# A change to a kernel

A Trainium2 kernel in raw Bass. Each change is traced through the code before it is run; then its result is given, and at the end why.

## The inputs

From the reference program:

~~~python
kernel_name = 'mk_macaron_d1_jaxref_r8_f661d2'
_drawn_inputs = setup_inputs
def setup_inputs(seed: int=0):
    np.random.seed(seed)
    _w = jnp.asarray
    def _L0_attn_setup():
        import jax, jax.numpy as jnp
        import numpy as np
        W_SEG = 256
        R = 4
        H = 16
        key = jax.random.key(seed)
        k0, k1, k2 = jax.random.split(key, 3)
        B, S, Hid = (2, 1024, 128)
        X = jax.random.normal(k0, (B, S, Hid), dtype=jnp.float32)
        Wq = jax.random.normal(k1, (Hid, Hid), dtype=jnp.float32) * 0.02
        bq = jnp.zeros((Hid,), jnp.float32)
        Wkv = jax.random.normal(k2, (Hid, 2 * Hid), dtype=jnp.float32) * 0.02
        bkv = jnp.zeros((2 * Hid,), jnp.float32)
        return {'X': X, 'Wq': Wq, 'bq': bq, 'Wkv': Wkv, 'bkv': bkv}
    _L0_attn_in = _L0_attn_setup()
    def _L0_ffn_setup():
        import jax, jax.numpy as jnp
        import numpy as np
        B, S, D, H, E = (4, 256, 128, 512, 8)
        key = jax.random.key(seed)
        ks = jax.random.split(key, 8)
        s_d = 1.0 / np.sqrt(D)
        s_h = 1.0 / np.sqrt(H)
        return {'x': jax.random.normal(ks[0], (B, S, D), dtype=jnp.float32), 'gate_w': jax.random.uniform(ks[1], (E, D), jnp.float32, -s_d, s_d), 'gate_b': jax.random.uniform(ks[2], (E,), jnp.float32, -s_d, s_d), 'w1': jax.random.uniform(ks[3], (E, H, D), jnp.float32, -s_d, s_d), 'b1': jax.random.uniform(ks[4], (E, H), jnp.float32, -s_d, s_d), 'w2': jax.random.uniform(ks[5], (E, D, H), jnp.float32, -s_h, s_h), 'b2': jax.random.uniform(ks[6], (E, D), jnp.float32, -s_h, s_h)}
    _L0_ffn_in = _L0_ffn_setup()
    _d = {'L0_attn_X': _L0_attn_in['X'], 'L0_attn_Wq': _L0_attn_in['Wq'], 'L0_attn_bq': _L0_attn_in['bq'], 'L0_attn_Wkv': _L0_attn_in['Wkv'], 'L0_attn_bkv': _L0_attn_in['bkv'], 'L0_ffn_gate_w': _L0_ffn_in['gate_w'], 'L0_ffn_gate_b': _L0_ffn_in['gate_b'], 'L0_ffn_w1': _L0_ffn_in['w1'], 'L0_ffn_b1': _L0_ffn_in['b1'], 'L0_ffn_w2': _L0_ffn_in['w2'], 'L0_ffn_b2': _L0_ffn_in['b2']}
    _x0 = _d['L0_attn_X']
    _d['L0_attn_X'] = jax.random.normal(jax.random.fold_in(jax.random.key(seed), 1), (32, 256, 128), dtype=_x0.dtype)
    del _x0
    return _d
def setup_inputs(seed=0):
    import zlib
    import numpy as np
    out = dict(_drawn_inputs(seed))
    spreads = {'L0_attn_bq': (0.0, 0.8), 'L0_attn_bkv': (0.0, 0.1)}
    factors = {'L0_attn_Wq': 8.0, 'L0_attn_Wkv': 2.919}
    for name, (base, spread) in spreads.items():
        noise = np.random.default_rng([zlib.crc32(name.encode()), seed]).standard_normal(out[name].shape)
        drawn = base * np.exp(spread * noise) if base else spread * noise
        out[name] = jnp.asarray(drawn.astype(out[name].dtype))
    for name, factor in factors.items():
        out[name] = (out[name] * factor).astype(out[name].dtype)
    return out
~~~

## The kernel

This version passes the check below. Parts that the changes do not touch are left out, as marked.

~~~python
from contextlib import ExitStack
import numpy as np
import concourse.bass as bass
from concourse import mybir
ALU = mybir.AluOpType
ACT = mybir.ActivationFunctionType
AX = mybir.AxisListType
ENGINE = mybir.EngineType
F32 = mybir.dt.float32
BF16 = mybir.dt.bfloat16
I32 = mybir.dt.int32
U32 = mybir.dt.uint32
P = 128
HEADS, HEAD_DIM, R = 16, 8, 4
CLASS_HEADS = HEADS // R
CLASS_CH = CLASS_HEADS * HEAD_DIM
ROWS = CLASS_HEADS // 2
PAIR = 2 * (HEAD_DIM + 1)
TOKENS_MAX = 8192
REGION = TOKENS_MAX // P + 1
SLOTS_MAX = 40
C_IDENT, C_TRI, C_IOTA, C_LOWER, C_HEAD, C_SLOT, C_REGION, C_EXPERT, C_END = (
# ... lines 23 to 36 left out
def macaron_kernel(nc, x, w_qkv, b_qkv, gate_w, gate_b, w1, b1, w2, b2, consts, out):
    TOKENS, D = x.shape
    E = gate_w.shape[1]
    HID = w1.shape[2]
    HC = HID // P
    CHUNKS = TOKENS // (P * R)
    TILES = TOKENS // P
    groups = {(0, 0): (0, 2), (0, 1): (2, 4), (0, 2): (6, 6), (0, 3): (12, 4),
              (1, 0): (0, 4), (1, 1): (4, 4), (1, 2): (8, 4), (1, 3): (12, 4)}
    phases = list(groups)
    phase_no = {k: i for i, k in enumerate(phases)}
    LAST = 3
    QUAD, QUADS = 4, 10
    RING = QUAD * QUADS
    WORK = TILES + E - 1
    SLOTS = -(-WORK // QUAD) * QUAD
    spans = {}
    for f in range(2):
        at = 0
# ... lines 56 to 61 left out
    def table_slots(k):
        return -(-spans[k][1] // QUAD) * QUAD - spans[k][0]
    W = D + 8
    C_MEAN, C_RSTD, C_TOKEN = D, D + 1, D + 7
    STATS = 6
    OUT_W = D + STATS
    NOBODY = 1 << 20
    PACK = HID + HC + D
    WEIGHT_SLOTS = 6
    HC_ACT = 3
    SEQ = P // 2
    EPS = 1e-5
    SCALE = float(1.0 / np.sqrt(HEAD_DIM))
    QKV = 3 * CLASS_CH
    TG_MAX = max(chunks for _, chunks in groups.values()) * R
    sorted_rows = nc.dram_tensor("sorted_rows", ((1 + E * REGION) * P, W), F32, kind="Internal").ap()
    sorted_tiles = sorted_rows.rearrange("(n p) w -> n p w", p=P)
    x1 = nc.dram_tensor("x1", (TOKENS, OUT_W), F32, kind="Internal").ap()
    x_chunks = x.rearrange("(c p r) d -> p c r d", p=P, r=R)
    x1_chunks = x1.rearrange("(c p r) d -> p c r d", p=P, r=R)
    norms = {**{("ffn0", at): chunks for (f, _), (at, chunks) in groups.items() if f == 0},
             ("attn", 0): 2, ("attn", 2): CHUNKS - 2,
             **{("ffn1", at): chunks for (f, _), (at, chunks) in groups.items() if f == 1}}
    norm_no = {step: i for i, step in enumerate(norms)}
    TN_MAX = max(norms.values()) * R
    STEPS = range(-3, CHUNKS + 2)
    stream = [("ffn0", c) for c in range(CHUNKS)]
    for j in STEPS:
        stream += [("attn", j + 3)] * (j + 3 < CHUNKS) + [("ffn1", j - 2)] * (0 <= j - 2)
    stream_no = {step: n for n, step in enumerate(stream)}
    def stream_bank(n):
        return n % 2 if stream[n][0] == "ffn0" else 0
# ... lines 94 to 100 left out
        for row, tile in zip(final, outs[ahead:ahead + len(final)]):
# ... lines 102 to 104 left out
    RANK_TILE = 14
    def number(f, i):
        return f * WORK + i
    def ring(f, i):
        return (f * SLOTS + i) % RING
    def quad_of(f, i):
        return (f * SLOTS + i) // QUAD % QUADS
# ... lines 112 to 119 left out
    with ExitStack() as ctx:
        def sb(name, shape, dt=F32):
            return ctx.enter_context(nc.sbuf_tensor(name, shape, dt))
        def sem(name):
            return ctx.enter_context(nc.semaphore(name))
        bank = [ctx.enter_context(nc.psum_tensor(f"bank{i}", [P, 512], F32)) for i in range(8)]
        cst = sb("cst", [P, C_END])
        ident = cst[:, C_IDENT:C_IDENT + P]
        expert_iota = cst[:, C_IOTA:C_IOTA + E]
# ... lines 129 to 141 left out
        wqkv_sb = sb("wqkv_sb", [P, R, QKV])
        bqkv_sb = sb("bqkv_sb", [P, R, QKV])
        gate_c = sb("gate_c", [P, E])
        wqkv_c = sb("wqkv_c", [P, R, QKV])
        x_sb = sb("x_sb", [P, CHUNKS * R, W])
        token_no = x_sb[:].bitcast(I32)[:, :, C_TOKEN]
        filler = sb("filler", [P, W])
# ... lines 149 to 151 left out
        rstd_a = sb("rstd_a", [P, CHUNKS * R])
# ... lines 153 to 158 left out
        std = sb("std", [P, TN_MAX])
        xc_T = sb("xc_T", [P, 2, R, P])
        raw = sb("raw", [P, TG_MAX, E])
        logits = sb("logits", [P, TG_MAX, E])
        top = sb("top", [P, TG_MAX])
        hit = sb("hit", [P, TG_MAX, E])
        first = sb("first", [P, TG_MAX])
# ... lines 166 to 174 left out
        before = sb("before", [P, E + 1])
# ... lines 176 to 194 left out
        V_SLOTS = 3
        qkv = sb("qkv", [P, R, QKV])
        qk = sb("qk", [P, 2, R, CLASS_CH])
        q_by_class = sb("q_by_class", [P, R, P])
        k_by_head = sb("k_by_head", [P, CLASS_HEADS, P])
        v_pairs = sb("v_pairs", [P, V_SLOTS, R, ROWS, 2, PAIR])
        row_max = sb("row_max", [P, R * CLASS_HEADS])
        probs = sb("probs", [P, 2, R, CLASS_HEADS * SEQ])
        probsT = sb("probsT", [P, R * ROWS, P])
        inv_sum = sb("inv_sum", [P, R * CLASS_HEADS])
        attended = sb("attended", [P, R * CLASS_HEADS, HEAD_DIM])
        consts_loaded, weights_loaded = sem("consts_loaded"), sem("weights_loaded")
        x_loaded = [sem(f"x_loaded{c}") for c in range(CHUNKS)]
        pack_loaded, w2_loaded = sem("pack_loaded"), sem("w2_loaded")
        average_made, eps_made = sem("average_made"), sem("eps_made")
        means_done, centred = sem("means_done"), sem("centred")
        numbered = sem("numbered")
        fillers_made, fillers_stored = sem("fillers_made"), sem("fillers_stored")
        blocks_cleared = sem("blocks_cleared")
        v_done = sem("v_done")
        var_ready, std_ready, rstd_ready = sem("var_ready"), sem("std_ready"), sem("rstd_ready")
        xc_done, xc_copied = sem("xc_done"), sem("xc_copied")
        logits_done, logits_taken = sem("logits_done"), sem("logits_taken")
        onehot_ready, ranks_done = sem("onehot_ready"), sem("ranks_done")
        routed, tabled = sem("routed"), sem("tabled")
# ... lines 220 to 227 left out
        qkv_done, qkv_scaled, qk_ready, v_ready = sem("qkv_done"), sem("qkv_scaled"), sem("qk_ready"), sem("v_ready")
        qkT_done, q_ready, k_ready = sem("qkT_done"), sem("q_ready"), sem("k_ready")
        scores_done, shifted, exp_done = sem("scores_done"), sem("shifted"), sem("exp_done")
        probsT_done, probsT_copied = sem("probsT_done"), sem("probsT_copied")
        ctx_done, ctx_used, x2_ready = sem("ctx_done"), sem("ctx_used"), sem("x2_ready")
        block = ctx.enter_context(nc.Block())
        def logits_bank(k):
            return 2 + k[1] % 2 if k[0] == 0 else 3
        def ranks_of(k):
            n = (groups[k][1] * R + 1) * E
            if k[0] == 0:
                return bank[6 + k[1] % 2][:, 0:n]
            if k[1] == LAST:
                return bank[7][:, 0:n]
            at = groups[k][1] * R * E
            return bank[3][:, at:at + n]
        def wait_landed(eng, q):
            for m in (q - 1, q):
                if m >= 0:
                    eng.wait_ge(landed[m % 2], 16 * (m // 2 + 1))
# ... lines 248 to 253 left out
        def _(sp):
# ... lines 255 to 257 left out
            sp.dma_start(w_pack[:, :, HID:HID + HC], b1.rearrange("p (e c) -> p e c", c=HC)).then_inc(pack_loaded, 16)
            sp.dma_start(w_pack[:, :, HID + HC:PACK], b2.partition_broadcast(P)).then_inc(pack_loaded, 16)
            sp.dma_start(w2_sb[:], w2).then_inc(w2_loaded, 16)
            sp.wait_ge(fillers_made, 2)
            sp.dma_start(sorted_tiles[0], filler[:]).then_inc(fillers_stored, 16)
            sp.wait_ge(fillers_stored, 16)
            sp.wait_ge(pack_loaded, 48)
# ... lines 265 to 316 left out
        def _(pool):
# ... lines 318 to 321 left out
            nc.gpsimd.memset(x_sb[:, :, D:C_TOKEN], 0.0).then_inc(numbered, 1)
            nc.gpsimd.memset(filler[:, 0:C_TOKEN], 0.0).then_inc(fillers_made, 1)
            nc.gpsimd.iota(filler_no, [[0, 1]], base=NOBODY, channel_multiplier=0).then_inc(fillers_made, 1)
            nc.gpsimd.memset(q_by_class[:], 0.0).then_inc(blocks_cleared, 1)
            nc.gpsimd.memset(v_pairs[:], 0.0).then_inc(blocks_cleared, 1)
            pool.wait_ge(blocks_cleared, 2)
            for h in range(2):
# ... lines 329 to 355 left out
        def _(act):
# ... lines 357 to 361 left out
            def deviation(step):
                act.wait_ge(var_ready, norm_no[step] + 1)
                n = norms[step] * R
                nc.scalar.activation(std[:, 0:n], var[:, 0:n], ACT.Sqrt, bias=eps[:]).then_inc(std_ready, 1)
            def copy_chunk(use, c):
                n = stream_no[use, c]
                act.wait_ge(xc_done, n + 1)
                nc.scalar.activation(xc_T[:, n % 2, :, :], bank[stream_bank(n)][:, :], ACT.Copy).then_inc(xc_copied, 1)
# ... lines 370 to 390 left out
            def attention_step(j):
                if 0 <= j + 2 < CHUNKS:
                    n = j + 2
                    act.wait_ge(qkv_done, n + 1)
                    if n >= 1:
                        act.wait_ge(v_ready, n)
                    for r in range(R):
                        i = n * R + r
                        last = nc.scalar.activation(qkv[:, r, :], bank[1][:, r * QKV:(r + 1) * QKV], ACT.Copy,
                                                    scale=rstd_a[:, i:i + 1])
                    last.then_inc(qkv_scaled, 1)
                if j + 3 < CHUNKS:
                    copy_chunk("attn", j + 3)
                if 0 <= j < CHUNKS:
                    for s in range(2):
                        act.wait_ge(probsT_done, 2 * j + s + 1)
                        nc.scalar.activation(probsT[:, 4 * s:4 * s + 4, :], bank[6 + s][:, :],
                                             ACT.Copy).then_inc(probsT_copied, 1)
                if 0 <= j - 2:
                    copy_chunk("ffn1", j - 2)
                if 0 <= j + 2 < CHUNKS:
                    act.wait_ge(qkT_done, j + 3)
                    for r in range(R):
                        s = slice(r * CLASS_CH, (r + 1) * CLASS_CH)
                        last = nc.scalar.activation(q_by_class[s, r, :], bank[2][s, 0:P], ACT.Copy)
                    last.then_inc(q_ready, 1)
                    for h in range(CLASS_HEADS):
                        last = nc.scalar.activation(k_by_head[:, h, :], bank[2][:, P:2 * P], ACT.Copy,
                                                    scale=head_mask[:, h:h + 1])
                    last.then_inc(k_ready, 1)
                if 0 <= j + 1 < CHUNKS:
                    for s in range(2):
                        act.wait_ge(shifted, 2 * (j + 1) + s + 1)
                        part = probs[:, (j + 1) % 2, 2 * s:2 * s + 2, :]
                        nc.scalar.activation(part, part, ACT.Exp, scale=SCALE).then_inc(exp_done, 1)
# ... lines 426 to 433 left out
            act.wait_ge(blocks_cleared, 2 + 2 * V_SLOTS)
            copy_chunk("attn", 0)
            deviation(("attn", 0))
            deviation(("attn", 2))
            for j in STEPS:
                if j > STEPS[0]:
                    attention_step(j)
                for g in range(LAST):
                    at, chunks = groups[1, g]
                    if j == at + chunks + 1:
                        deviation(("ffn1", at))
            experts(1, {0: lambda: deviation(("ffn1", groups[1, LAST][0]))})
        @block.vector
        def _(dve):
            count = [0]
            def done(ins):
                count[0] += 1
                return ins.then_inc(v_done, 1)
            def own():
                dve.wait_ge(v_done, count[0])
# ... lines 454 to 456 left out
            def centre():
                dve.wait_ge(means_done, 1)
                nc.vector.tensor_tensor(gate_c[:], gate_sb[:], bank[4][:, 0:E], ALU.subtract).then_inc(centred, 1)
                nc.vector.tensor_tensor(wqkv_c[:].rearrange("p r n -> p (r n)"),
                                        wqkv_sb[:].rearrange("p r n -> p (r n)"), bank[5][:, 0:R * QKV],
                                        ALU.subtract).then_inc(centred, 1)
            def moments(use, c):
                for i in range(c * R, (c + 1) * R):
                    done(nc.vector.bn_stats(stats[use][:, i, :], x_sb[:, i, 0:D]))
            def variance(step):
# ... lines 467 to 485 left out
            def invert(step):
                use, at = step
                n = norms[step] * R
                dve.wait_ge(std_ready, norm_no[step] + 1)
                nc.vector.reciprocal(rstd[use][:, at * R:at * R + n], std[:, 0:n]).then_inc(rstd_ready, 1)
                dve.wait_ge(rstd_ready, norm_no[step] + 1)
            def per_expert(ap, w):
                return ap.unsqueeze(1).to_broadcast([P, w, ap.shape[1]])
            def per_token(ap, w=E):
                return ap.unsqueeze(2).to_broadcast([P, ap.shape[1], w])
            def logits_of(k):
                n = groups[k][1] * R
                return bank[logits_bank(k)][:, 0:n * E].rearrange("p (t e) -> p t e", e=E)
            def take_logits(k):
                n = groups[k][1] * R
                dve.wait_ge(logits_done, sum(groups[k]) + k[0] * CHUNKS)
                done(nc.vector.tensor_copy(raw[:, 0:n], logits_of(k)))
                own()
                dve.sem_inc(logits_taken, 1)
            def pick(k, taken=False):
# ... lines 506 to 614 left out
            def whole(steps):
                for _ in steps:
                    pass
# ... lines 618 to 671 left out
            def attention_step(j):
# ... lines 673 to 690 left out
                if 0 <= j - 1 < CHUNKS:
                    n = j - 1
                    dve.wait_ge(ctx_done, n + 1)
                    got = bank[6][:, 0:R * ROWS * PAIR].rearrange("p (w d) -> p w d", d=HEAD_DIM + 1)
                    done(nc.vector.reciprocal(inv_sum[:], got[:, :, HEAD_DIM]))
                    own()
                    nc.vector.tensor_tensor(attended[:], got[:, :, 0:HEAD_DIM],
                                            inv_sum[:].unsqueeze(2).to_broadcast([P, R * CLASS_HEADS, HEAD_DIM]),
                                            ALU.mult).then_inc(ctx_used, 1)
                    dve.wait_ge(ctx_used, n + 1)
                    chunk = x_sb[:, n * R:(n + 1) * R, :]
                    mine = bass.AP(chunk.tensor, chunk.offset,
                                   [chunk.ap[0], [W + HEAD_DIM, R], [R * HEAD_DIM, CLASS_HEADS], [1, HEAD_DIM]])
                    nc.vector.tensor_tensor(mine, mine, attended[:].rearrange("p (r h) d -> p r h d", r=R),
                                            ALU.add).then_inc(x2_ready, 1)
                    dve.wait_ge(x2_ready, n + 1)
                    moments("ffn1", n)
                if 0 <= j + 1 < CHUNKS:
                    n = j + 1
                    for s in range(2):
                        dve.wait_ge(scores_done, 2 * n + s + 1)
                        sc = bank[4 + s][:, :].rearrange("p (h q) -> p h q", q=SEQ)
                        m = row_max[:, 8 * s:8 * s + 8]
                        done(nc.vector.tensor_reduce(m, sc, AX.X, ALU.max))
                        own()
                        nc.vector.tensor_tensor(
                            probs[:, n % 2, 2 * s:2 * s + 2, :].rearrange("p r (h q) -> p (r h) q", q=SEQ), sc,
                            m.unsqueeze(2).to_broadcast([P, 8, SEQ]), ALU.subtract).then_inc(shifted, 1)
            def first_moments(lo, hi):
                for c in range(lo, hi):
                    dve.wait_ge(x_loaded[c], 16)
                    moments("ffn0", c)
# ... lines 723 to 749 left out
            whole(list_tiles((0, 3)))
            dve.wait_ge(pack_loaded, 48)
            experts(0, {})
            for c in range(2):
                dve.wait_ge(x_loaded[c], 32)
            variance(("attn", 0))
            invert(("attn", 0))
            for c in range(2, CHUNKS):
                dve.wait_ge(x_loaded[c], 32)
            variance(("attn", 2))
            invert(("attn", 2))
            dve.wait_ge(blocks_cleared, 2 + 2 * V_SLOTS)
            for j in STEPS:
                attention_step(j)
                for g in range(LAST):
                    at, chunks = groups[1, g]
                    seen = at + chunks
                    if j == seen:
                        variance(("ffn1", at))
                    if j == seen + 1:
                        invert(("ffn1", at))
                    if j == seen + 2:
                        whole(pick((1, g)))
                    if j == seen + 4:
                        whole(place_rows((1, g)))
                        if (1, g) in spans and g < LAST - 1:
                            whole(list_tiles((1, g)))
            last = (1, LAST)
            variance(("ffn1", groups[last][0]))
            take_logits(last)
# ... lines 780 to 791 left out
        def _(pe):
            def transpose_chunk(use, c):
                n = stream_no[use, c]
                if use == "ffn1":
                    pe.wait_ge(x2_ready, c + 1)
                else:
                    pe.wait_ge(x_loaded[c], 16 if use == "ffn0" else 32)
                depth = 2 if use == "ffn0" else 1
                if n >= depth:
                    pe.wait_ge(xc_copied, n + 1 - depth)
                for r in range(R):
                    last = nc.tensor.transpose(bank[stream_bank(n)][:, r * P:(r + 1) * P], x_sb[:, c * R + r, 0:D],
                                               ident)
                last.then_inc(xc_done, 1)
            def gate(f, c):
                n = stream_no[f"ffn{f}", c]
                k = next(k for k in phases if k[0] == f and groups[k][0] <= c < sum(groups[k]))
                pe.wait_ge(xc_copied, n + 1)
                for r in range(R):
                    t = (c - groups[k][0]) * R + r
                    last = nc.tensor.matmul(bank[logits_bank(k)][:, t * E:(t + 1) * E], xc_T[:, n % 2, r, :], gate_c[:],
                                            start=True, stop=True)
                last.then_inc(logits_done, 1)
            def rank(k):
                n = groups[k][1] * R
                at = ranks_of(k)
                pe.wait_ge(onehot_ready, phase_no[k] + 1)
                for t in range(n):
                    later = at[:, (t + 1) * E:(n + 1) * E].rearrange("p (t e) -> p t e", e=E)
                    last = nc.tensor.matmul(later, ones[:], onehot[:, t:t + 1, :].to_broadcast([P, n - t, E]),
                                            start=(t == 0), stop=(t == n - 1), skip_group_check=True)
                    if t == 0:
                        nc.tensor.matmul(at[:, 0:n * E], tri[:], onehot[:, 0:n].rearrange("p t e -> p (t e)"),
                                         start=False, stop=False, skip_group_check=True)
                last.then_inc(ranks_done, 1)
# ... lines 827 to 869 left out
                        chores[i]()
                output(WORK - 1, of_quad[(WORK - 1) % QUAD])
            def attention_step(j):
                if 0 <= j + 2 < CHUNKS:
                    n = j + 2
                    m = stream_no["attn", n]
                    pe.wait_ge(xc_copied, m + 1)
                    if n >= 1:
                        pe.wait_ge(qkv_scaled, n)
                    for r in range(R):
                        last = nc.tensor.matmul(bank[1][:, r * QKV:(r + 1) * QKV], xc_T[:, m % 2, r, :],
                                                wqkv_c[:, r, :], start=True, stop=True)
                    last.then_inc(qkv_done, 1)
                if 0 <= j + 1 < CHUNKS:
                    n = j + 1
                    pe.wait_ge(q_ready, n + 1)
                    pe.wait_ge(k_ready, n + 1)
                    for r in range(R):
                        if n >= 1 and r % 2 == 0:
                            pe.wait_ge(shifted, 2 * n - 1 + r // 2)
                        for b in range(2):
                            s = slice(b * SEQ, (b + 1) * SEQ)
                            last = nc.tensor.matmul(bank[4 + r // 2][s, (r % 2) * 256:(r % 2) * 256 + 256],
                                                    q_by_class[:, r, s], k_by_head[:, :, s], start=True, stop=True)
                        if r % 2:
                            last.then_inc(scores_done, 1)
                if j + 3 < CHUNKS:
                    transpose_chunk("attn", j + 3)
                if 0 <= j < CHUNKS:
# ... lines 899 to 904 left out
                            last = nc.tensor.transpose(bank[6 + s][:, u * P:(u + 1) * P],
                                                       probs[:, j % 2, r, w * P:(w + 1) * P], ident)
                        last.then_inc(probsT_done, 1)
                if 0 <= j - 2:
                    transpose_chunk("ffn1", j - 2)
                if 0 <= j + 2 < CHUNKS:
                    pe.wait_ge(qk_ready, j + 3)
                    for s in range(2):
                        last = nc.tensor.transpose(bank[2][:, s * P:(s + 1) * P],
                                                   qk[:, s, :, :].rearrange("p r n -> p (r n)"), ident)
                    last.then_inc(qkT_done, 1)
                if 0 <= j < CHUNKS:
# ... lines 917 to 923 left out
                                                        v_pairs[:, j % V_SLOTS, u // ROWS, u % ROWS, b, :],
                                                        start=True, stop=True)
                    last.then_inc(ctx_done, 1)
                if 0 <= j - 2:
                    c = j - 2
                    for g in range(LAST):
                        at, chunks = groups[1, g]
                        if c == at + chunks:
                            pe.wait_ge(logits_taken, phase_no[1, g] + 1)
                        if c == at + chunks + 2:
                            pe.wait_ge(routed, phase_no[1, g] + 1)
                    gate(1, c)
            pe.wait_ge(consts_loaded, 16)
            pe.wait_ge(weights_loaded, 64)
            pe.wait_ge(average_made, 1)
# ... lines 939 to 941 left out
            for c in range(CHUNKS + 1):
                if c < CHUNKS:
                    transpose_chunk("ffn0", c)
                if c == 1:
                    pe.wait_ge(centred, 1)
                if c >= 1:
                    gate(0, c - 1)
                if c == 5:
                    rank((0, 0))
                if c == 10:
                    rank((0, 1))
            rank((0, 2))
            rank((0, 3))
            pe.wait_ge(w2_loaded, 16)
            experts(0, {})
            pe.wait_ge(centred, 2)
            pe.wait_ge(blocks_cleared, 2 + 2 * V_SLOTS)
            for j in STEPS:
                attention_step(j)
                for g in range(LAST):
                    if j == sum(groups[1, g]) + 3:
                        rank((1, g))
            pe.wait_ge(logits_taken, phase_no[1, LAST] + 1)
            pe.wait_ge(routed, phase_no[1, LAST - 1] + 1)
            experts(1, {RANK_TILE: lambda: rank((1, LAST))})
def kernel(L0_attn_X, L0_attn_Wq, L0_attn_bq, L0_attn_Wkv, L0_attn_bkv, L0_ffn_gate_w, L0_ffn_gate_b,
# ... lines 968 to 990 left out
    for name, a in arrays.items():
        a = np.ascontiguousarray(a)
        maps[f"in_{name}"] = a
        args.append(nc.dram_tensor(f"in_{name}", a.shape, mybir.dt.from_np(a.dtype), kind="ExternalInput").ap())
    args.append(nc.dram_tensor("out_x", arrays["x"].shape, F32, kind="ExternalOutput").ap())
    macaron_kernel(nc, *args)
    got = run_bass_kernel_spmd(nc, [maps], core_ids=[0])
    return got.results[0]["out_x"].reshape(shape)
~~~

## The check

Each version is built for the chip and then run in the instruction-level simulator with its race detector on. The run must end, and the outputs must be finite and agree with the reference within bounds. A version can fail by a data race, a semaphore race, a deadlock, NaN or inf, wrong values, a read of memory that it has not written, or a refusal by the build. The simulator fills memory that was never written with NaN and refuses most reads of bytes that still belong to an earlier tile.

## Change 1, to the kernel above

~~~diff
--- before.py
+++ after.py
@@ -73,6 +73,7 @@
     EPS = 1e-5
     SCALE = float(1.0 / np.sqrt(HEAD_DIM))
     QKV = 3 * CLASS_CH
+    QKVG = QKV + E
     TG_MAX = max(chunks for _, chunks in groups.values()) * R
     sorted_rows = nc.dram_tensor("sorted_rows", ((1 + E * REGION) * P, W), F32, kind="Internal").ap()
     sorted_tiles = sorted_rows.rearrange("(n p) w -> n p w", p=P)
@@ -80,14 +81,14 @@
     x_chunks = x.rearrange("(c p r) d -> p c r d", p=P, r=R)
     x1_chunks = x1.rearrange("(c p r) d -> p c r d", p=P, r=R)
     norms = {**{("ffn0", at): chunks for (f, _), (at, chunks) in groups.items() if f == 0},
-             ("attn", 0): 2, ("attn", 2): CHUNKS - 2,
+             ("attn", 0): 3, ("attn", 3): CHUNKS - 3,
              **{("ffn1", at): chunks for (f, _), (at, chunks) in groups.items() if f == 1}}
     norm_no = {step: i for i, step in enumerate(norms)}
     TN_MAX = max(norms.values()) * R
     STEPS = range(-3, CHUNKS + 2)
     stream = [("ffn0", c) for c in range(CHUNKS)]
     for j in STEPS:
-        stream += [("attn", j + 3)] * (j + 3 < CHUNKS) + [("ffn1", j - 2)] * (0 <= j - 2)
+        stream += [("attn", j + 3)] * (j + 3 < CHUNKS)
     stream_no = {step: n for n, step in enumerate(stream)}
     def stream_bank(n):
         return n % 2 if stream[n][0] == "ffn0" else 0
@@ -122,7 +123,10 @@
             return ctx.enter_context(nc.sbuf_tensor(name, shape, dt))
         def sem(name):
             return ctx.enter_context(nc.semaphore(name))
-        bank = [ctx.enter_context(nc.psum_tensor(f"bank{i}", [P, 512], F32)) for i in range(8)]
+        bank = [ctx.enter_context(nc.psum_tensor(f"bank{i}", [P, 512], F32)) for i in range(2)]
+        classes = ctx.enter_context(nc.psum_tensor("classes", [P, R, 512], F32))
+        bank += [classes[:, r, :] for r in range(R)]
+        bank += [ctx.enter_context(nc.psum_tensor(f"bank{i}", [P, 512], F32)) for i in range(6, 8)]
         cst = sb("cst", [P, C_END])
         ident = cst[:, C_IDENT:C_IDENT + P]
         expert_iota = cst[:, C_IOTA:C_IOTA + E]
@@ -142,7 +146,10 @@
         wqkv_sb = sb("wqkv_sb", [P, R, QKV])
         bqkv_sb = sb("bqkv_sb", [P, R, QKV])
         gate_c = sb("gate_c", [P, E])
-        wqkv_c = sb("wqkv_c", [P, R, QKV])
+        gate_mean = sb("gate_mean", [P, E])
+        wqkv_c = sb("wqkv_c", [P, R, QKVG])
+        gate_rows = sb("gate_rows", [P, E])
+        gate_by_class = sb("gate_by_class", [P, R, E])
         x_sb = sb("x_sb", [P, CHUNKS * R, W])
         token_no = x_sb[:].bitcast(I32)[:, :, C_TOKEN]
         filler = sb("filler", [P, W])
@@ -159,6 +166,8 @@
         std = sb("std", [P, TN_MAX])
         xc_T = sb("xc_T", [P, 2, R, P])
         raw = sb("raw", [P, TG_MAX, E])
+        raw_x1 = sb("raw_x1", [P, CHUNKS * R, E])
+        att_T = sb("att_T", [P, P])
         logits = sb("logits", [P, TG_MAX, E])
         top = sb("top", [P, TG_MAX])
         hit = sb("hit", [P, TG_MAX, E])
@@ -195,19 +204,21 @@
         V_SLOTS = 3
         qkv = sb("qkv", [P, R, QKV])
         qk = sb("qk", [P, 2, R, CLASS_CH])
-        q_by_class = sb("q_by_class", [P, R, P])
+        q_T = sb("q_T", [P, P])
         k_by_head = sb("k_by_head", [P, CLASS_HEADS, P])
         v_pairs = sb("v_pairs", [P, V_SLOTS, R, ROWS, 2, PAIR])
         row_max = sb("row_max", [P, R * CLASS_HEADS])
         probs = sb("probs", [P, 2, R, CLASS_HEADS * SEQ])
         probsT = sb("probsT", [P, R * ROWS, P])
         inv_sum = sb("inv_sum", [P, R * CLASS_HEADS])
-        attended = sb("attended", [P, R * CLASS_HEADS, HEAD_DIM])
+        attended = sb("attended", [P, 2, R * CLASS_HEADS, HEAD_DIM])
         consts_loaded, weights_loaded = sem("consts_loaded"), sem("weights_loaded")
         x_loaded = [sem(f"x_loaded{c}") for c in range(CHUNKS)]
         pack_loaded, w2_loaded = sem("pack_loaded"), sem("w2_loaded")
         average_made, eps_made = sem("average_made"), sem("eps_made")
         means_done, centred = sem("means_done"), sem("centred")
+        gate_rows_loaded, gate_ready = sem("gate_rows_loaded"), sem("gate_ready")
+        att_T_done, att_T_copied = sem("att_T_done"), sem("att_T_copied")
         numbered = sem("numbered")
         fillers_made, fillers_stored = sem("fillers_made"), sem("fillers_stored")
         blocks_cleared = sem("blocks_cleared")
@@ -232,15 +243,14 @@
         ctx_done, ctx_used, x2_ready = sem("ctx_done"), sem("ctx_used"), sem("x2_ready")
         block = ctx.enter_context(nc.Block())
         def logits_bank(k):
-            return 2 + k[1] % 2 if k[0] == 0 else 3
+            return bank[2 + k[1] % 2] if k[0] == 0 else bank[3][:, 256:512]
         def ranks_of(k):
             n = (groups[k][1] * R + 1) * E
             if k[0] == 0:
                 return bank[6 + k[1] % 2][:, 0:n]
             if k[1] == LAST:
                 return bank[7][:, 0:n]
-            at = groups[k][1] * R * E
-            return bank[3][:, at:at + n]
+            return bank[4][:, 256:256 + n]
         def wait_landed(eng, q):
             for m in (q - 1, q):
                 if m >= 0:
@@ -258,6 +268,11 @@
             sp.dma_start(w_pack[:, :, HID:HID + HC], b1.rearrange("p (e c) -> p e c", c=HC)).then_inc(pack_loaded, 16)
             sp.dma_start(w_pack[:, :, HID + HC:PACK], b2.partition_broadcast(P)).then_inc(pack_loaded, 16)
             sp.dma_start(w2_sb[:], w2).then_inc(w2_loaded, 16)
+            for r in range(R):
+                for h in range(CLASS_HEADS):
+                    row, channel = r * CLASS_CH + h * HEAD_DIM, (h * R + r) * HEAD_DIM
+                    sp.dma_start(gate_rows[row:row + HEAD_DIM, :],
+                                 gate_w[channel:channel + HEAD_DIM, :]).then_inc(gate_rows_loaded, 16)
             sp.wait_ge(fillers_made, 2)
             sp.dma_start(sorted_tiles[0], filler[:]).then_inc(fillers_stored, 16)
             sp.wait_ge(fillers_stored, 16)
@@ -322,7 +337,7 @@
             nc.gpsimd.memset(x_sb[:, :, D:C_TOKEN], 0.0).then_inc(numbered, 1)
             nc.gpsimd.memset(filler[:, 0:C_TOKEN], 0.0).then_inc(fillers_made, 1)
             nc.gpsimd.iota(filler_no, [[0, 1]], base=NOBODY, channel_multiplier=0).then_inc(fillers_made, 1)
-            nc.gpsimd.memset(q_by_class[:], 0.0).then_inc(blocks_cleared, 1)
+            nc.gpsimd.memset(gate_by_class[:], 0.0).then_inc(blocks_cleared, 1)
             nc.gpsimd.memset(v_pairs[:], 0.0).then_inc(blocks_cleared, 1)
             pool.wait_ge(blocks_cleared, 2)
             for h in range(2):
@@ -396,9 +411,11 @@
                         act.wait_ge(v_ready, n)
                     for r in range(R):
                         i = n * R + r
-                        last = nc.scalar.activation(qkv[:, r, :], bank[1][:, r * QKV:(r + 1) * QKV], ACT.Copy,
-                                                    scale=rstd_a[:, i:i + 1])
-                    last.then_inc(qkv_scaled, 1)
+                        nc.scalar.activation(qkv[:, r, :], bank[1][:, r * QKVG:r * QKVG + QKV], ACT.Copy,
+                                             scale=rstd_a[:, i:i + 1])
+                    nc.scalar.activation(raw_x1[:, n * R:(n + 1) * R, :],
+                                         bank[1][:, 0:R * QKVG].rearrange("p (r n) -> p r n", r=R)[:, :, QKV:QKVG],
+                                         ACT.Copy).then_inc(qkv_scaled, 1)
                 if j + 3 < CHUNKS:
                     copy_chunk("attn", j + 3)
                 if 0 <= j < CHUNKS:
@@ -406,16 +423,14 @@
                         act.wait_ge(probsT_done, 2 * j + s + 1)
                         nc.scalar.activation(probsT[:, 4 * s:4 * s + 4, :], bank[6 + s][:, :],
                                              ACT.Copy).then_inc(probsT_copied, 1)
-                if 0 <= j - 2:
-                    copy_chunk("ffn1", j - 2)
+                if 0 <= j - 1 < CHUNKS:
+                    act.wait_ge(att_T_done, j)
+                    nc.scalar.activation(att_T[:], bank[0][:, 0:P], ACT.Copy).then_inc(att_T_copied, 1)
                 if 0 <= j + 2 < CHUNKS:
                     act.wait_ge(qkT_done, j + 3)
-                    for r in range(R):
-                        s = slice(r * CLASS_CH, (r + 1) * CLASS_CH)
-                        last = nc.scalar.activation(q_by_class[s, r, :], bank[2][s, 0:P], ACT.Copy)
-                    last.then_inc(q_ready, 1)
+                    nc.scalar.activation(q_T[:], bank[1][:, 0:P], ACT.Copy).then_inc(q_ready, 1)
                     for h in range(CLASS_HEADS):
-                        last = nc.scalar.activation(k_by_head[:, h, :], bank[2][:, P:2 * P], ACT.Copy,
+                        last = nc.scalar.activation(k_by_head[:, h, :], bank[1][:, P:2 * P], ACT.Copy,
                                                     scale=head_mask[:, h:h + 1])
                     last.then_inc(k_ready, 1)
                 if 0 <= j + 1 < CHUNKS:
@@ -434,13 +449,14 @@
             act.wait_ge(blocks_cleared, 2 + 2 * V_SLOTS)
             copy_chunk("attn", 0)
             deviation(("attn", 0))
-            deviation(("attn", 2))
             for j in STEPS:
                 if j > STEPS[0]:
                     attention_step(j)
+                if j == 0:
+                    deviation(("attn", 3))
                 for g in range(LAST):
                     at, chunks = groups[1, g]
-                    if j == at + chunks + 1:
+                    if j == at + chunks:
                         deviation(("ffn1", at))
             experts(1, {0: lambda: deviation(("ffn1", groups[1, LAST][0]))})
         @block.vector
@@ -457,9 +473,21 @@
             def centre():
                 dve.wait_ge(means_done, 1)
                 nc.vector.tensor_tensor(gate_c[:], gate_sb[:], bank[4][:, 0:E], ALU.subtract).then_inc(centred, 1)
-                nc.vector.tensor_tensor(wqkv_c[:].rearrange("p r n -> p (r n)"),
-                                        wqkv_sb[:].rearrange("p r n -> p (r n)"), bank[5][:, 0:R * QKV],
+                done(nc.vector.tensor_copy(gate_mean[:], bank[4][:, 0:E]))
+                nc.vector.tensor_tensor(wqkv_c[:, :, 0:QKV], wqkv_sb[:],
+                                        bank[5][:, 0:R * QKV].rearrange("p (r n) -> p r n", r=R),
                                         ALU.subtract).then_inc(centred, 1)
+            def gate_for_attention():
+                dve.wait_ge(centred, 1)
+                dve.wait_ge(blocks_cleared, 2)
+                dve.wait_ge(gate_rows_loaded, 16 * R * CLASS_HEADS)
+                own()
+                done(nc.vector.tensor_copy(wqkv_c[:, :, QKV:QKVG], gate_c[:].unsqueeze(1).to_broadcast([P, R, E])))
+                own()
+                for r in range(R):
+                    s = slice(r * CLASS_CH, (r + 1) * CLASS_CH)
+                    nc.vector.tensor_tensor(gate_by_class[s, r, :], gate_rows[s, :], gate_mean[s, :],
+                                            ALU.subtract).then_inc(gate_ready, 1)
             def moments(use, c):
                 for i in range(c * R, (c + 1) * R):
                     done(nc.vector.bn_stats(stats[use][:, i, :], x_sb[:, i, 0:D]))
@@ -495,11 +523,12 @@
                 return ap.unsqueeze(2).to_broadcast([P, ap.shape[1], w])
             def logits_of(k):
                 n = groups[k][1] * R
-                return bank[logits_bank(k)][:, 0:n * E].rearrange("p (t e) -> p t e", e=E)
+                return logits_bank(k)[:, 0:n * E].rearrange("p (t e) -> p t e", e=E)
             def take_logits(k):
-                n = groups[k][1] * R
+                at, n = groups[k][0] * R, groups[k][1] * R
                 dve.wait_ge(logits_done, sum(groups[k]) + k[0] * CHUNKS)
-                done(nc.vector.tensor_copy(raw[:, 0:n], logits_of(k)))
+                own()
+                done(nc.vector.tensor_tensor(raw[:, 0:n], logits_of(k), raw_x1[:, at:at + n, :], ALU.add))
                 own()
                 dve.sem_inc(logits_taken, 1)
             def pick(k, taken=False):
@@ -691,31 +720,45 @@
                 if 0 <= j - 1 < CHUNKS:
                     n = j - 1
                     dve.wait_ge(ctx_done, n + 1)
+                    if n >= 2:
+                        dve.wait_ge(att_T_done, n - 1)
+                    mine = attended[:, n % 2]
                     got = bank[6][:, 0:R * ROWS * PAIR].rearrange("p (w d) -> p w d", d=HEAD_DIM + 1)
                     done(nc.vector.reciprocal(inv_sum[:], got[:, :, HEAD_DIM]))
                     own()
-                    nc.vector.tensor_tensor(attended[:], got[:, :, 0:HEAD_DIM],
+                    nc.vector.tensor_tensor(mine, got[:, :, 0:HEAD_DIM],
                                             inv_sum[:].unsqueeze(2).to_broadcast([P, R * CLASS_HEADS, HEAD_DIM]),
                                             ALU.mult).then_inc(ctx_used, 1)
                     dve.wait_ge(ctx_used, n + 1)
                     chunk = x_sb[:, n * R:(n + 1) * R, :]
-                    mine = bass.AP(chunk.tensor, chunk.offset,
-                                   [chunk.ap[0], [W + HEAD_DIM, R], [R * HEAD_DIM, CLASS_HEADS], [1, HEAD_DIM]])
-                    nc.vector.tensor_tensor(mine, mine, attended[:].rearrange("p (r h) d -> p r h d", r=R),
+                    theirs = bass.AP(chunk.tensor, chunk.offset,
+                                     [chunk.ap[0], [W + HEAD_DIM, R], [R * HEAD_DIM, CLASS_HEADS], [1, HEAD_DIM]])
+                    nc.vector.tensor_tensor(theirs, theirs, mine.rearrange("p (r h) d -> p r h d", r=R),
                                             ALU.add).then_inc(x2_ready, 1)
                     dve.wait_ge(x2_ready, n + 1)
                     moments("ffn1", n)
                 if 0 <= j + 1 < CHUNKS:
+                    dve.wait_ge(scores_done, j + 2)
+                placing = None
+                for g in range(LAST):
+                    seen = sum(groups[1, g])
+                    if j == seen + 1:
+                        take_logits((1, g))
+                    if j == seen + 3:
+                        placing = place_rows((1, g))
+                        next(placing)
+                if 0 <= j + 1 < CHUNKS:
                     n = j + 1
                     for s in range(2):
-                        dve.wait_ge(scores_done, 2 * n + s + 1)
-                        sc = bank[4 + s][:, :].rearrange("p (h q) -> p h q", q=SEQ)
-                        m = row_max[:, 8 * s:8 * s + 8]
+                        sc = classes[:, 2 * s:2 * s + 2, 0:CLASS_HEADS * SEQ].rearrange("p r (h q) -> p r h q", q=SEQ)
+                        m = row_max[:, 8 * s:8 * s + 8].rearrange("p (r h) -> p r h", r=2)
                         done(nc.vector.tensor_reduce(m, sc, AX.X, ALU.max))
                         own()
                         nc.vector.tensor_tensor(
-                            probs[:, n % 2, 2 * s:2 * s + 2, :].rearrange("p r (h q) -> p (r h) q", q=SEQ), sc,
-                            m.unsqueeze(2).to_broadcast([P, 8, SEQ]), ALU.subtract).then_inc(shifted, 1)
+                            probs[:, n % 2, 2 * s:2 * s + 2, :].rearrange("p r (h q) -> p r h q", q=SEQ), sc,
+                            m.unsqueeze(3).to_broadcast([P, 2, CLASS_HEADS, SEQ]), ALU.subtract).then_inc(shifted, 1)
+                if placing:
+                    whole(placing)
             def first_moments(lo, hi):
                 for c in range(lo, hi):
                     dve.wait_ge(x_loaded[c], 16)
@@ -750,17 +793,19 @@
             whole(list_tiles((0, 3)))
             dve.wait_ge(pack_loaded, 48)
             experts(0, {})
-            for c in range(2):
+            for c in range(3):
                 dve.wait_ge(x_loaded[c], 32)
             variance(("attn", 0))
             invert(("attn", 0))
-            for c in range(2, CHUNKS):
-                dve.wait_ge(x_loaded[c], 32)
-            variance(("attn", 2))
-            invert(("attn", 2))
+            gate_for_attention()
             dve.wait_ge(blocks_cleared, 2 + 2 * V_SLOTS)
             for j in STEPS:
                 attention_step(j)
+                if j == 0:
+                    for c in range(3, CHUNKS):
+                        dve.wait_ge(x_loaded[c], 32)
+                    variance(("attn", 3))
+                    invert(("attn", 3))
                 for g in range(LAST):
                     at, chunks = groups[1, g]
                     seen = at + chunks
@@ -768,12 +813,9 @@
                         variance(("ffn1", at))
                     if j == seen + 1:
                         invert(("ffn1", at))
-                    if j == seen + 2:
-                        whole(pick((1, g)))
-                    if j == seen + 4:
-                        whole(place_rows((1, g)))
-                        if (1, g) in spans and g < LAST - 1:
-                            whole(list_tiles((1, g)))
+                        whole(pick((1, g), True))
+                    if j == seen + 3 and (1, g) in spans and g < LAST - 1:
+                        whole(list_tiles((1, g)))
             last = (1, LAST)
             variance(("ffn1", groups[last][0]))
             take_logits(last)
@@ -792,26 +834,34 @@
         def _(pe):
             def transpose_chunk(use, c):
                 n = stream_no[use, c]
-                if use == "ffn1":
-                    pe.wait_ge(x2_ready, c + 1)
-                else:
-                    pe.wait_ge(x_loaded[c], 16 if use == "ffn0" else 32)
+                pe.wait_ge(x_loaded[c], 16 if use == "ffn0" else 32)
                 depth = 2 if use == "ffn0" else 1
                 if n >= depth:
                     pe.wait_ge(xc_copied, n + 1 - depth)
+                if use == "attn" and c >= 5:
+                    pe.wait_ge(att_T_copied, c - 4)
                 for r in range(R):
                     last = nc.tensor.transpose(bank[stream_bank(n)][:, r * P:(r + 1) * P], x_sb[:, c * R + r, 0:D],
                                                ident)
                 last.then_inc(xc_done, 1)
-            def gate(f, c):
-                n = stream_no[f"ffn{f}", c]
-                k = next(k for k in phases if k[0] == f and groups[k][0] <= c < sum(groups[k]))
+            def gate(c):
+                n = stream_no["ffn0", c]
+                k = next(k for k in phases if k[0] == 0 and groups[k][0] <= c < sum(groups[k]))
                 pe.wait_ge(xc_copied, n + 1)
                 for r in range(R):
                     t = (c - groups[k][0]) * R + r
-                    last = nc.tensor.matmul(bank[logits_bank(k)][:, t * E:(t + 1) * E], xc_T[:, n % 2, r, :], gate_c[:],
+                    last = nc.tensor.matmul(logits_bank(k)[:, t * E:(t + 1) * E], xc_T[:, n % 2, r, :], gate_c[:],
                                             start=True, stop=True)
                 last.then_inc(logits_done, 1)
+            def gate_attended(c):
+                k = next(k for k in phases if k[0] == 1 and groups[k][0] <= c < sum(groups[k]))
+                at = (c - groups[k][0]) * R * E
+                if c == 0:
+                    pe.wait_ge(gate_ready, R)
+                pe.wait_ge(att_T_copied, c + 1)
+                nc.tensor.matmul(logits_bank(k)[:, at:at + R * E], att_T[:],
+                                 gate_by_class[:].rearrange("p r e -> p (r e)"), start=True,
+                                 stop=True).then_inc(logits_done, 1)
             def rank(k):
                 n = groups[k][1] * R
                 at = ranks_of(k)
@@ -870,29 +920,36 @@
                         chores[i]()
                 output(WORK - 1, of_quad[(WORK - 1) % QUAD])
             def attention_step(j):
+                if 0 <= j - 2:
+                    pe.wait_ge(shifted, 2 * min(j + 1, CHUNKS))
+                    gate_attended(j - 2)
+                for g in range(LAST):
+                    if j == sum(groups[1, g]) + 3:
+                        rank((1, g))
+                if 0 <= j + 1 < CHUNKS:
+                    n = j + 1
+                    pe.wait_ge(q_ready, n + 1)
+                    pe.wait_ge(k_ready, n + 1)
+                    if n >= 1:
+                        pe.wait_ge(shifted, 2 * n)
+                    for r in range(R):
+                        rows_r = slice(r * CLASS_CH, (r + 1) * CLASS_CH)
+                        for b in range(2):
+                            s = slice(b * SEQ, (b + 1) * SEQ)
+                            last = nc.tensor.matmul(classes[s, r, 0:CLASS_HEADS * SEQ], q_T[rows_r, s],
+                                                    k_by_head[rows_r, :, s], start=True, stop=True)
+                    last.then_inc(scores_done, 1)
                 if 0 <= j + 2 < CHUNKS:
                     n = j + 2
                     m = stream_no["attn", n]
                     pe.wait_ge(xc_copied, m + 1)
                     if n >= 1:
-                        pe.wait_ge(qkv_scaled, n)
+                        pe.wait_ge(q_ready, n)
+                        pe.wait_ge(k_ready, n)
                     for r in range(R):
-                        last = nc.tensor.matmul(bank[1][:, r * QKV:(r + 1) * QKV], xc_T[:, m % 2, r, :],
+                        last = nc.tensor.matmul(bank[1][:, r * QKVG:(r + 1) * QKVG], xc_T[:, m % 2, r, :],
                                                 wqkv_c[:, r, :], start=True, stop=True)
                     last.then_inc(qkv_done, 1)
-                if 0 <= j + 1 < CHUNKS:
-                    n = j + 1
-                    pe.wait_ge(q_ready, n + 1)
-                    pe.wait_ge(k_ready, n + 1)
-                    for r in range(R):
-                        if n >= 1 and r % 2 == 0:
-                            pe.wait_ge(shifted, 2 * n - 1 + r // 2)
-                        for b in range(2):
-                            s = slice(b * SEQ, (b + 1) * SEQ)
-                            last = nc.tensor.matmul(bank[4 + r // 2][s, (r % 2) * 256:(r % 2) * 256 + 256],
-                                                    q_by_class[:, r, s], k_by_head[:, :, s], start=True, stop=True)
-                        if r % 2:
-                            last.then_inc(scores_done, 1)
                 if j + 3 < CHUNKS:
                     transpose_chunk("attn", j + 3)
                 if 0 <= j < CHUNKS:
@@ -905,12 +962,18 @@
                             last = nc.tensor.transpose(bank[6 + s][:, u * P:(u + 1) * P],
                                                        probs[:, j % 2, r, w * P:(w + 1) * P], ident)
                         last.then_inc(probsT_done, 1)
-                if 0 <= j - 2:
-                    transpose_chunk("ffn1", j - 2)
+                if 0 <= j - 1 < CHUNKS:
+                    c = j - 1
+                    pe.wait_ge(ctx_used, c + 1)
+                    pe.wait_ge(xc_copied, CHUNKS + min(CHUNKS, j + 4))
+                    if c >= 1:
+                        pe.wait_ge(att_T_copied, c)
+                    nc.tensor.transpose(bank[0][:, 0:P], attended[:, c % 2].rearrange("p h d -> p (h d)"),
+                                        ident).then_inc(att_T_done, 1)
                 if 0 <= j + 2 < CHUNKS:
                     pe.wait_ge(qk_ready, j + 3)
                     for s in range(2):
-                        last = nc.tensor.transpose(bank[2][:, s * P:(s + 1) * P],
+                        last = nc.tensor.transpose(bank[1][:, s * P:(s + 1) * P],
                                                    qk[:, s, :, :].rearrange("p r n -> p (r n)"), ident)
                     last.then_inc(qkT_done, 1)
                 if 0 <= j < CHUNKS:
@@ -924,15 +987,6 @@
                                                         v_pairs[:, j % V_SLOTS, u // ROWS, u % ROWS, b, :],
                                                         start=True, stop=True)
                     last.then_inc(ctx_done, 1)
-                if 0 <= j - 2:
-                    c = j - 2
-                    for g in range(LAST):
-                        at, chunks = groups[1, g]
-                        if c == at + chunks:
-                            pe.wait_ge(logits_taken, phase_no[1, g] + 1)
-                        if c == at + chunks + 2:
-                            pe.wait_ge(routed, phase_no[1, g] + 1)
-                    gate(1, c)
             pe.wait_ge(consts_loaded, 16)
             pe.wait_ge(weights_loaded, 64)
             pe.wait_ge(average_made, 1)
@@ -945,7 +999,7 @@
                 if c == 1:
                     pe.wait_ge(centred, 1)
                 if c >= 1:
-                    gate(0, c - 1)
+                    gate(c - 1)
                 if c == 5:
                     rank((0, 0))
                 if c == 10:
@@ -958,9 +1012,6 @@
             pe.wait_ge(blocks_cleared, 2 + 2 * V_SLOTS)
             for j in STEPS:
                 attention_step(j)
-                for g in range(LAST):
-                    if j == sum(groups[1, g]) + 3:
-                        rank((1, g))
             pe.wait_ge(logits_taken, phase_no[1, LAST] + 1)
             pe.wait_ge(routed, phase_no[1, LAST - 1] + 1)
             experts(1, {RANK_TILE: lambda: rank((1, LAST))})
~~~

### Trace

1. The diff in order.
 - `QKVG = QKV + E` = 96 + 8 = 104.
 - `norms`: the attention split 2/14 becomes 3/13. `stream` loses its ffn1 entries.
 - PSUM: `classes` [P, 4, 512] stands for banks 2 to 5.
 - SBUF: `gate_mean`, a wider `wqkv_c`, `gate_rows`, `gate_by_class`, `raw_x1`, `att_T`, `q_T`, and `attended` with two slots.
 - Semaphores: `gate_rows_loaded`, `gate_ready`, `att_T_done`, `att_T_copied`.
 - `logits_bank` for f=1 is bank 3, columns 256:512. `ranks_of` is bank 4 from column 256.
 - SP: 16 small loads of `gate_rows`. Pool: memset of `gate_by_class`.
 - ACT: scaling from 104-wide blocks plus `raw_x1`; `att_T` copy; `q_T`/`k_by_head` from bank 1; `deviation(("attn", 3))` after step 0; the ffn1 deviation one step earlier.
 - DVE: `gate_mean` copy, `gate_for_attention`, an adding `take_logits`, two `attended` slots, one scores wait, rescheduled pick and placement.
 - PE: `gate_attended`, row-tiled scores, reordered steps, `att_T` transpose.

2. Shapes. Bank 1 holds 4 × 104 = 416 fp32, within 512. Rank columns are (16+1)·8 = 136, so bank 4 uses 256:392. Logits for four chunks take 4·32 = 128 columns of bank 3, 256:384. `TN_MAX` becomes 13·4 = 52, which fits every norm.

3. Scores. `q_T[rows_r, s]` has K=32 starting at partition 32r and M=64 landing at partition 0 or 64; `k_by_head[rows_r, :, s]` starts at the same partition. Do different row tiles meet in one bank? The Trainium skill's PSUM page says writes from different row tiles of one tiling mode into one bank × quadrant can collide. Here class r writes only `classes[s, r, 0:256]`, bank 2+r, so the four row tiles have four banks. Within a bank only column tiles differ.

4. Bank 1 reuse. Chunk n+1's qkv matmul waits `q_ready` and `k_ready` at n+1, so the copies of the chunk n transposes are finished. The transposes wait `qk_ready`; its DVE producer is in left-out lines. `qkv_scaled` now rides on the `raw_x1` copy.

5. Bank 0. At PE step 1, chunk 4 is transposed, then `xc_copied` 16+5 = 21 is awaited, and attended chunk 0 is transposed. At step 2, chunk 5 waits `att_T_copied` 1. At step 12, chunk 15 waits 11, the count left by step 11. At step 13 and later the `xc_copied` wait stays at 32. The bank is ordered.

6. `att_T` and `attended`. ACT's copy for chunk c waits `att_T_done` c+1. PE issues `gate_attended(c-1)` at the start of step c+1, before that transpose, and matmuls complete in program order. DVE rewrites slot n%2 after `att_T_done` n-1, which is the transpose of chunk n-2. Both are ordered.

7. Bank 3 and bank 4 sharing. For group (1,0), seen = 4. PE step 5 gates chunk 3, so `logits_done` = 20. DVE step 5 waits `scores_done` 7, reads the logits, then increments `shifted` to 14. PE step 6 waits `shifted` 14 before its next write. The rank matmuls at step 7 precede the chunk 8 scores, and `next(placing)` reads after `scores_done` 9. Whether `place_rows` reads bank 4 again after its first yield is in left-out lines.

8. Deadlock test. DVE step j needs scores j+1 from PE step j, which needs `shifted` 2(j+1) from DVE step j-1. PE's `att_T` transpose needs `ctx_used` j from DVE step j, ahead of that step's shift. At step 4, ACT waits for `variance(("ffn1", 0))` after its own exp work, and DVE reaches it after step 4. No cycle appears in the printed waits.

9. `take_logits` now adds `raw_x1`. For f=0 nothing has written `raw_x1`. Do f=0 phases call it? PE waits `logits_taken` at `phase_no[1, LAST] + 1` = 8, so the first four increments come from f=0 phases, either through this function or from a separate increment in `pick`. `pick` is left out, so this stays an open risk of an unwritten read.

10. The new columns of `wqkv_c`. Writer: `done(nc.vector.tensor_copy(wqkv_c[:, :, QKV:QKVG], ...))` in `gate_for_attention`, issued after `experts(0, {})`, `variance(("attn", 0))` and `invert(("attn", 0))`. It increments `v_done` only. Reader: PE step -2, n = 0, `nc.tensor.matmul(bank[1][:, r * QKVG:(r + 1) * QKVG], xc_T[:, m % 2, r, :], wqkv_c[:, r, :], ...)`, reading all 104 columns.
 PE's waits before it are these:
 - `centred` 2: both increments come from `centre()`, and the second one belongs to the write of columns 0:QKV. It comes before the gate columns are written.
 - `blocks_cleared` 8: the printed increments are Pool work, and DVE also merely waits on it.
 - `x_loaded[0]` 32: a load.
 - `xc_copied` 17: ACT's `copy_chunk("attn", 0)`.
 The `q_ready` waits need n ≥ 1. `gate_ready` is awaited only at `gate_attended(0)`, PE step 2.

11. Can `xc_copied` 17 carry the order indirectly? ACT issues `copy_chunk("attn", 0)` before `deviation(("attn", 0))`. DVE's `invert(("attn", 0))` waits for that deviation, and the gate-column copy follows the invert. The copy therefore lies downstream of the very event that releases PE. Nothing holds PE back, and PE would normally read first. Chunk 1 is safe: its `q_ready` 1 descends from DVE's loop, after `gate_for_attention`. Chunk 0 is not.

12. `rstd_a` for chunk 0. ACT step -2 waits only `qkv_done` 1, then uses `scale=rstd_a[:, i:i + 1]`. Before the change, ACT's `deviation(("attn", 2))` came before the loop. It waited `var_ready` from a variance issued after `invert(("attn", 0))` and its own `rstd_ready` wait, so the reciprocal was covered. The diff moves the replacement, `deviation(("attn", 3))`, after step 0. For n = 0 the `v_ready` wait is skipped. No printed wait orders DVE's reciprocal before ACT's read. Chunks 1 and 2 are covered by `v_ready` 1 and 2.
 Chunk 3 at ACT step 1 waits `v_ready` 3. DVE step 0 can produce that, so it alone does not cover the second invert. ACT's `deviation(("attn", 3))` comes before that invert too. `copy_chunk` runs after the scaling. `qkv_done` 4 comes from PE step 1, which waits `shifted` 4 for scores 2; chunk 1 shifts in DVE step 0, also before the invert. Chunk 3's scale is therefore unordered as well.

13. `gate_by_class`. Its memset is followed by `blocks_cleared` 2, DVE waits it, the four writes raise `gate_ready` to 4, and PE waits R = 4 before the first use. `gate_rows` waits 16·16 = 256, the full total. Both close.

14. Weighing. The missing order on `wqkv_c`'s gate columns exists on every schedule, since PE step -2 has no wait that descends from the DVE copy. The `rstd_a` accesses of chunks 0 and 3 have the same defect. Unwritten columns could also show as NaN, and step 9 could expose an unwritten read earlier, but that depends on left-out lines. With the race detector on, the forecast is a data race in SBUF around the first qkv matmul or its scaling.

Verdict before the run: it fails with a data race (chance of passing: 4 in 100).

### Result

The version read memory that it had not written, or went out of bounds.

~~~text
RuntimeError: Attempt to read data for sbuf tensor wqkv_c (id: 19) accessed memory that's partially uninitialized
~~~

## Trying a fix

Step 10 found this: `wqkv_c` in the message has its gate columns 96:104 unwritten when the first qkv matmul reads all 104. The cut message gives no columns. `gate_ready` follows that copy, so its wait moves forward; step 12's chunk 3 slip gets an `rstd_ready` wait.

~~~diff
--- before.py
+++ after.py
@@ -455,4 +455,5 @@
                 if j == 0:
                     deviation(("attn", 3))
+                    act.wait_ge(rstd_ready, norm_no["attn", 3] + 1)
                 for g in range(LAST):
                     at, chunks = groups[1, g]
@@ -944,4 +945,6 @@
                     m = stream_no["attn", n]
                     pe.wait_ge(xc_copied, m + 1)
+                    if n == 0:
+                        pe.wait_ge(gate_ready, R)
                     if n >= 1:
                         pe.wait_ge(q_ready, n)
~~~

`gate_ready` 4 follows the copy's `own()` and the first invert, so it orders chunk 0's weights and, through `qkv_done` 1, its scale. PE has already transposed chunk 0 at step -3, so no cycle forms. `rstd_ready` 6 covers chunks 3 to 15; DVE needs only ACT's preceding deviation. The remaining risk is a fault hidden behind the first, chiefly bank 4 reads in the left-out `place_rows`, or a value error. Chance of passing: 77 in 100.

The patched version passed the check.

The pass confirms that the two waits order the accesses and close no cycle, though no run tested the `rstd_ready` hunk alone. It was not run on a chip. The patch cures the fault, but chunk 0's qkv matmul now also waits for the `gate_by_class` writes, giving up that overlap. "DVE needs only ACT's preceding deviation" is false: DVE also waits for `x_loaded[c]` 32, chunks 3 to 15. "Its wait moves forward" is also inexact: the patch adds an earlier wait, and the old one in `gate_attended` stays.

## Why change 1 failed

The deciding rule is the check's refusal of a read of memory that the version has not written. Before the change, `centred` 2 counted the write of the whole of `wqkv_c`, so PE's wait protected every column that the matmul read.

By the Trainium skill's architecture page, engines run in parallel and synchronize only through semaphores, so a chip would also be harmed: leftover SBUF bytes could serve as gate weights for chunk 0, spoiling `raw_x1` and its routing (not run).

The trace in hindsight. Steps 10 and 11 reached the cause, including that PE "would normally read first". Step 14 then named the wrong first symptom: "Unwritten columns could also show as NaN", with a data race ranked above. It called the columns unwritten, yet did not draw the consequence for the check. The unordered write was the first one to those bytes: `centre()` writes only `wqkv_c[:, :, 0:QKV]`, and the copy in `gate_for_attention` is the only printed write of `QKV:QKVG`. With DVE's invert and the waits at the head of `gate_for_attention` still ahead of the copy, the check's listed "read of memory that it has not written" was the likely first stop.

Step 12's second fault was not reported in the failing version, which stopped earlier. Step 9's open risk did not materialise: the patched version keeps the adding `take_logits` unchanged. Recounted, the semaphore values in steps 5, 7 and 12 hold.

To carry over. When a change widens an operand and fills the new columns in a separate, later instruction, check that the reader waits for that instruction or for something ordered after it, as `gate_ready` is here. If it does not and the late write is the first to those bytes, expect an unwritten read when the reader's release comes upstream of the write.
